# A change to a kernel

A Trainium2 kernel in raw Bass. Each change is traced through the code before it is run; then its result is given, and at the end why.

## The inputs

From the reference program:

~~~python
kernel_name = 'mk_gnn_resnorm_d2_gnn_r8_f70c3b'
~~~

The reference program's inputs, by name, type and shape:

~~~text
x: float32 [1250, 512]
src: int32 [21250]
dst: int32 [21250]
node_vec1: float32 [1250, 1]
L0_gnn_W1: float32 [512, 1024]
L0_gnn_b1: float32 [1024]
L0_gnn_W2: float32 [1024, 512]
L0_gnn_b2: float32 [512]
L0_gnn_eps: float32 [1]
L1_gnn_f_w1: float32 [64, 16]
L1_gnn_f_b1: float32 [16]
L1_gnn_f_w2: float32 [16, 16]
L1_gnn_f_b2: float32 [16]
L1_gnn_s1_w: float32 [4, 16, 512]
L1_gnn_s1_b: float32 [4, 512]
L1_gnn_b1_w: float32 [4, 16, 512]
L1_gnn_b1_b: float32 [4, 512]
L1_gnn_wq: float32 [4, 512, 512]
L1_gnn_bq: float32 [4, 512]
L1_gnn_wk: float32 [4, 512, 512]
L1_gnn_bk: float32 [4, 512]
L1_gnn_wv: float32 [4, 512, 512]
L1_gnn_bv: float32 [4, 512]
L1_gnn_wo: float32 [4, 512, 512]
L1_gnn_bo: float32 [4, 512]
L1_gnn_s2_w: float32 [4, 16, 512]
L1_gnn_s2_b: float32 [4, 512]
L1_gnn_b2_w: float32 [4, 16, 512]
L1_gnn_b2_b: float32 [4, 512]
L1_gnn_m_w1: float32 [4, 512, 512]
L1_gnn_m_b1: float32 [4, 512]
L1_gnn_m_w2: float32 [4, 512, 512]
L1_gnn_m_b2: float32 [4, 512]
~~~

## The kernel

This version passes the check below. Parts that the changes do not touch are left out, as marked.

~~~python
from contextlib import ExitStack
import numpy as np
import concourse.bass as bass
from concourse import mybir
ALU = mybir.AluOpType
ACT = mybir.ActivationFunctionType
AX = mybir.AxisListType
F32 = mybir.dt.float32
F32R = mybir.dt.float32r
BF16 = mybir.dt.bfloat16
F16 = mybir.dt.float16
I32 = mybir.dt.int32
P = 128
N = 1250
D = 512
E = 21250
H1 = 1024
L = 4
H = 4
KD = D // P
NT = -(-N // P)
NP = NT * P
ET = 125
NE = E // ET
HOT = 4
NEP = 2 * NE + 4
NOTHING = -1e30
LOWEST = -1e29
EPS = 1e-5
BANK = 512
ROUND = 12582912.0
TWO_PI = (6.28125, 0.0019353071693331003, 1.0253131677018246e-11)
GROUPS = [(0, 512), (512, 512), (1024, N - 1024)]
TILES_OF = [range(0, 4), range(4, 8), range(8, NT)]
NG = NT // 2
UNITS = [(g, h, s) for g in range(NG) for h in range(H) for s in range(2)]
def rows(t):
    return min(P, N - t * P)
ON_SCALAR = ("XT", "H", "M1", "T", "K")
ON_VECTOR = ("NB", "C1", "C2", "Y", "WO", "FS", "FB", "T", "M2", "Q", "K", "V")
STEPS = ("W", "OS", "QP", "N0", "SIN", "EXP", "AV", "S0")
MASK_PLACE = (0, 1, 2, 3, 0, 2, 3, 0, 2, 3)
HALVES = (range(0, NT // 2), range(NT // 2, NT))
def after(jobs, job, step):
    n = jobs.index(job) + 1
    return jobs[:n] + [step] + jobs[n:]
def l0_jobs():
    jobs = [("XT", t, 0) for t in range(NT)]
    jobs += [("NB", m, g) for g in range(3) for m in range(KD)]
    jobs += [("H", m, g) for g in range(3) for m in range(H1 // P)]
    for job, step in ((("H", 0, 2), "C2"), (("H", 1, 1), "C1")):
        for g in (2, 1, 0):
            jobs = after(jobs, job, (step, g, 0))
    jobs = after(jobs, ("H", 7, 0), ("SIN", 0, 0))
    jobs = after(jobs, ("H", 3, 1), ("EXP", 0, 0))
    return jobs
# ... lines 57 to 76 left out
def wo_m1_jobs():
    jobs = after(turned_and_dense("WO", "M1", "M1"), ("WO", 0, 0), ("AV", 0, 0))
    jobs = [("OS", t, 0) for t in range(2)] + jobs
    for t in range(2, NT):
        jobs.insert(jobs.index(("WO", t - 2, 0)), ("OS", t, 0))
    return after(jobs, ("M1", 1, 1), ("W", "M2", 0))
def qkv_jobs(product):
    jobs = turned_and_dense(product, "Q", "Q")
    jobs = after(jobs, ("Q", 1, 1), ("W", "K", 0))
    jobs += [("K", m, g) for g in range(3) for m in range(KD)]
    jobs = after(jobs, ("K", KD - 1, 1), ("W", "V", 0))
    jobs += [("V", t, 0) for t in range(NT)]
    jobs = after(jobs, ("V", NT - 3, 0), ("S0", 0, 0))
    for gh in range(2):
        jobs = after(jobs, ("V", 2 + gh, 0), ("QP", gh, 0))
    return jobs
def m2_last_jobs():
    return [("M2", t, 0) for t in range(NT)]
class Counts:
    def __init__(self, jobs, before=None):
        self.jobs, self.products, self.before = jobs, [], before
# ... lines 98 to 114 left out
    def eight_before(self, n):
        if n >= 8:
            return self.products[n - 8], self
        if self.before:
            return self.before.products[n - 8], self.before
        return None, self
class Now:
    def __init__(self, made, act, dve, block):
        self.made, self.act, self.dve, self.block = made, act, dve, block
def gnn_kernel(nc, x_in, src, dst, noise, W1, b1, W2, b2, eps0, f_w1, f_b1, f_w2, f_b2, s1_w, s1_b,
# ... lines 125 to 134 left out
    U = len(UNITS)
    GH = NG * H
    def now(i, eng=None):
        values = [i * per[n] + start[n] for n in range(3)]
        if eng is not None:
            values = [eng.snap(value) for value in values]
        return Now(*values, i)
    def y_stats(t):
        return 2 * t
    def n0_stats(t):
        return 2 * t + 1
    zero_now = Now(0, 0, 0, -1)
    last = now(L - 1)
    W_IN_BLOCK = {"WO": 3, "M1": 4, "M2": 5, "Q": 6, "K": 7, "V": 8}
    def w_index(kind, block):
        return 6 * block + W_IN_BLOCK[kind]
    def w_parts(kind, block):
        return (6 + KD - 1) * block + W_IN_BLOCK[kind] + 1 + (KD - 1) * (W_IN_BLOCK[kind] >= W_IN_BLOCK["WO"])
    def w_place(kind):
        return (W_IN_BLOCK[kind] + 1) % 2
    def w_loads(kind, block):
        c = W_IN_BLOCK[kind]
        return 3 * block + ((c + 1) // 2 if c % 2 else c // 2 + 1)
    x_spill = nc.dram_tensor("x_spill", (NT * P, D), F32, kind="Internal").ap()
    rec_dram = nc.dram_tensor("rec_dram", (4, 2 * P), F32, kind="Internal").ap()
    x_first = nc.dram_tensor("x_first", (NT * P, D), F32, kind="Internal").ap()
    mask_dram = nc.dram_tensor("mask_dram", (NT, P, NP), F32, kind="Internal").ap()
    with ExitStack() as ctx:
        def sb(name, shape, dt=F32):
            return ctx.enter_context(nc.sbuf_tensor(name, shape, dt))
        def sem(name):
            return ctx.enter_context(nc.semaphore(name))
# ... lines 167 to 175 left out
        small = sb("small", [P, 2, 4])
        rec = sb("rec", [P, 4, 2])
        eps1 = sb("eps1", [P, 1])
        table = sb("table", [1, NT + 1], I32)
# ... lines 180 to 182 left out
        SLAB = [("x", 20480), ("v_low", 5120), ("cond", 5024), ("q", 20480), ("kh", 40960), ("v", 20480), ("yp", 40960), ("q_parts", 4096),
                ("w", 32768), ("y", 6144), ("film", 4096), ("film_raw", 4096), ("row_bias", 6144)]
        base = -(-nc.sbuf_base // 32) * 32
        sb("slab", [P, sum(n for _, n in SLAB) // 4 + 8])
        offset = {}
        for name, size in SLAB:
            offset[name] = base
            base += size
        def at(part, plus, name, shape, dt=F32):
            return nc.alloc_sbuf_tensor_at(name, shape, dt, offset=offset[part] + plus)
# ... lines 193 to 208 left out
        s_first = at("x", 0, "s_first", [P, NP])
        rep = at("row_bias", 0, "rep", [P, 4, 2 * P])
        def s_of(u):
            n = u % 2
            return s[0:rows(n + 2 * UNITS[u][0]), n * NP:(n + 1) * NP] if u else s_first[:]
        def masked_of(u):
            n = u % 2
            return masked_s[0:rows(n + 2 * UNITS[u][0]), n, :] if u else s_first[:]
        def turn_bank(half, R):
            return ps_flat[:, (3 + 2 * half) * BANK:(3 + 2 * half) * BANK + NT // 2 * P].rearrange("p (t r) -> p t r", r=P)[:, :, 0:R]
        def sums(gh, wd):
            return ps[:, 7, gh % 2 * 2 * P:gh % 2 * 2 * P + wd]
        def turned_places(gh, half):
            first = HALVES[half][0]
            return slice(first + half * (gh % 2) * (NT // 2), first + half * (gh % 2) * (NT // 2) + NT // 2)
        y = at("y", 0, "y", [P, 3, D])
        film = at("film", 0, "film", [96, 2 * D], F32R)
        film_raw = at("film_raw", 0, "film_raw_t", [96, 2 * D])
        row_bias = at("row_bias", 0, "row_bias_t", [P, 3, D])
        relu_out = at("v", 0, "relu_out", [P, 2, D])
        counts = at("kh", 0, "counts", [P, NT, NP])
        phase = at("yp", 20480, "phase", [64, 2, N])
        xT = at("q", 0, "xT", [P, KD, N])
        x_high = at("w", 0, "x_high", [P, NT, D], F32R)
        x_low = at("x", 0, "x_low", [P, NT, D], F32R)
        mask_out = at("yp", 20480, "mask_out", [P, 2, NP])
        mask_log = at("yp", 30720, "mask_log", [P, 2, NP])
        hidden = at("kh", 0, "hidden", [P, H1 // P, N])
        w1_l0 = at("w", 20480, "w1_l0", [P, KD, H1])
        w2_l0 = at("w", 0, "w2_l0", [P, H1 // P, D])
        x1 = at("v", 0, "x1", [P, NT, D])
        iota_n = at("yp", 0, "iota_n", [P, NP], F16)
        hot = at("yp", 2560, "hot", [P, HOT, NP + P], BF16)
        idx_rows = at("yp", 14848, "idx_rows", [P, 4, ET], I32)
        idx_f = at("yp", 16896, "idx_f", [P, 4, ET])
        span = at("yp", 18944, "span", [P, 4, NT])
        tl = at("yp", 19200, "tl", [NT, 2, NE])
        tl_iota = at("yp", 20608, "tl_iota", [NT, NE])
        tl_i32 = at("yp", 21504, "tl_i32", [NT, NE], I32)
        parts = at("yp", 24896, "parts", [1, 3, NT])
        most = at("yp", 25024, "most", [1, 1])
        spans = at("yp", 24832, "spans", [P, 4])
        bounds = at("yp", 24576, "bounds", [NT, 4])
        edge_of = at("yp", 24640, "edge_of", [NT, 2])
        edge_of_i = at("yp", 24672, "edge_of_i", [NT, 2], I32)
        earlier = at("yp", 24704, "earlier", [NT, NT])
        rel = at("v", 0, "rel", [NT, 3, NE])
        emb = at("v", 0, "emb", [64, KD, N])
        edge = at("film", 0, "edge", [ET, 2, NEP])
        minus_dst = at("v", 10240, "minus_dst", [ET, NEP])
        dst_gap = at("v", 12288, "dst_gap", [ET, 2, P])
        f_mats = at("q_parts", 0, "f_mats", [64, 32])
        ps = ctx.enter_context(nc.psum_tensor("ps", [P, 8, BANK], F32))
        ps_flat = ps[:].rearrange("p b c -> p (b c)")
        idx_in, x_in_s, small_in, noise_in = sem("idx_in"), sem("x_loaded"), sem("small_in"), sem("noise_in")
        w1_in, w2_in, b2_in = sem("w1_in"), sem("w2_in"), sem("b2_in")
        consts = sem("consts")
        idx_t, tiles_s = sem("idx_transposed"), sem("edge_tables")
        bounds_ready, bounds_turned = sem("bounds_ready"), sem("bounds_turned")
        dv = sem("dve_step")
        hot_ready, hot_used = sem("hot_ready"), sem("hot_used")
        gap_ready, dst_hot_ready, minus_dst_ready = sem("dst_gap_ready"), sem("dst_hot_ready"), sem("minus_dst_ready")
        counts_out = sem("counts_out")
        cond_dve, cond_act = sem("cond_dve"), sem("cond_act")
        made = sem("product_made")
        act_out, dve_out = sem("copied_by_scalar"), sem("copied_by_vector")
        stat_s, mv_ready, rstd_ready, ve_s, biased = (
            sem("stats_made"), sem("mean_var_ready"), sem("rstd_ready"), sem("ve"), sem("bias_added"))
        x_high_done, x_split, x_whole = sem("x_high"), sem("x_split"), sem("x_whole_again")
        l0_twice, l0_ready = sem("x_twice"), sem("l0_normed")
        mask_ln, mask_dve, mask_ready, mask_saved = sem("mask_ln"), sem("mask_dve"), sem("mask_ready"), [sem(f"mask_saved_{n}") for n in range(2)]
        mask_in = [sem(f"mask_in_{n}") for n in range(4)]
        padded, tails_clear = sem("padding_cleared"), sem("tails_clear")
        w_in = [sem("w_in_first"), sem("w_in_second")]
        w_high, w_ready = sem("w_high"), sem("w_ready")
        bqk_in, mb1_in, film_in = sem("bq_bk_in"), sem("m_b1_in"), sem("film_in")
        bv_in, bo_in, mb2_in = sem("bv_in"), sem("bo_in"), sem("m_b2_in")
        film_hi, film_ready = sem("film_high"), sem("film_ready")
        q_high, q_ready = sem("q_high"), sem("q_ready")
        o_high, o_ready = sem("o_high"), sem("o_ready")
        h_high, h_ready = sem("h_high"), sem("h_ready")
        scored, masked, negm_s, exp_done = sem("scored"), sem("masked"), sem("neg_max"), sem("exp_done")
        den_s, rec_ready, rec_saved, rep_in, scaled = sem("denominator"), sem("reciprocal"), sem("reciprocal_saved"), sem("reciprocal_spread"), sem("head_scaled")
        v_high, v_ready = sem("v_high"), sem("v_ready")
        x_spilled, x_back = sem("x_spilled"), [sem(f"x_back_{t}") for t in range(NT)]
        turned, p_high, p_ready, summed, head_out = sem("turned"), sem("weights_high"), sem("weights_ready"), sem("summed"), sem("head_out")
        x1_saved, x1_in, x1_late, added, y_out, out_s = sem("x1_saved"), sem("x1_in"), sem("x1_late"), sem("x1_added"), sem("y_out"), sem("out_written")
        passed = sem("passed_waits")
        block = ctx.enter_context(nc.Block())
        EXACT = 4096
        CONSTS = 12
        QUADS_AT, BEFORE_AT = 2 ** 8, 2 ** 14
        TILES_DONE = 13
        def all_edge_tiles(engine):
            found = []
            for j in range(0, NT, 4):
                n = min(4, NT - j)
                _, packed = nc.values_load_multi_w_load_instructions(table[0:1, j:j + n], engines=(engine,), min_val=0,
                                                                     max_val=2 ** 24 - 1)
                found += packed
            return found
        def edge_tiles(eng, packed):
            first = eng.snap(packed & (QUADS_AT - 1)).with_bounds(min_val=0, max_val=NE - 1)
            quads = eng.snap((packed >> 8) & (BEFORE_AT // QUADS_AT - 1)).with_bounds(min_val=1, max_val=NE // HOT + 1)
            before = eng.snap(packed >> 14).with_bounds(min_val=0, max_val=NT * (NE // HOT + 1))
            return first, quads, before
        @block.sync
        def _(sp):
            for a, ind in enumerate((src, dst)):
                r = ind.rearrange("(t e) -> t e", e=ET)
                sp.dma_start(idx_rows[:, 2 * a, :], r[0:P]).then_inc(idx_in, 16)
                sp.dma_start(idx_rows[0:NE - P, 2 * a + 1, :], r[P:NE]).then_inc(idx_in, 16)
            sp.dma_start(x[:, 0:NT - 1, :], x_in[0:(NT - 1) * P].rearrange("(t p) d -> p t d", p=P)).then_inc(x_in_s, 16)
            sp.dma_start(x[0:rows(NT - 1), NT - 1, :], x_in[(NT - 1) * P:N]).then_inc(x_in_s, 16)
            sp.dma_start(f_mats[0:64, 0:16], f_w1[:, :]).then_inc(small_in, 16)
            sp.dma_start(f_mats[0:16, 16:32], f_w2[:, :]).then_inc(small_in, 16)
            sp.dma_start(f_bias[:, 0:1], f_b1.rearrange("(p o) -> p o", o=1)).then_inc(small_in, 16)
            sp.dma_start(f_bias[:, 1:2], f_b2.rearrange("(p o) -> p o", o=1)).then_inc(small_in, 16)
            sp.dma_start(eps1[:], eps0.rearrange("(o n) -> o n", o=1).broadcast_to([P, 1])).then_inc(small_in, 16)
            sp.dma_start(l0_bias[:], b1.rearrange("(m p) -> p m", p=P), allow_slow_non_contiguous=True).then_inc(small_in, 16)
            sp.dma_start(w1_l0[:], W1.rearrange("(k p) n -> p k n", p=P)).then_inc(w1_in, 16)
            sp.dma_start(row_bias[:, 2, :], b2.rearrange("(o n) -> o n", o=1).broadcast_to([P, D])).then_inc(b2_in, 16)
            def load_col(n, b, i, s_):
                sp.dma_start(col_bias[:, n, :], b[i].rearrange("(m p) -> p m", p=P),
                             allow_slow_non_contiguous=True).then_inc(s_, 16)
            def load_row(n, b, i, s_):
                sp.dma_start(row_bias[:, n, :], b[bass.ds(i, 1)].broadcast_to([P, D])).then_inc(s_, 16)
            def load_film(i, sw, sb_, bw, bb):
                for c, (wt, bt) in enumerate(((sw, sb_), (bw, bb))):
                    for r in range(3):
                        sp.dma_start(film_raw[32 * r:32 * r + 16, c * D:(c + 1) * D], wt[i]).then_inc(film_in, 16)
                        sp.dma_start(film_raw[32 * r + 16:32 * r + 17, c * D:(c + 1) * D], bt[bass.ds(i, 1)]).then_inc(film_in, 16)
            def load_w(kind, wt, i):
                p = w_place(kind)
                sp.dma_start(w_raw[:, p, 1, :, :], wt[i].rearrange("(k p) n -> p k n", p=P)).then_inc(w_in[p], 16)
            load_col(0, bq, 0, bqk_in)
            load_col(1, bk, 0, bqk_in)
            load_col(2, m_b1, 0, mb1_in)
            load_row(0, bv, 0, bv_in)
            load_row(1, bo, 0, bo_in)
            for t in range(NT):
                sp.wait_ge(mask_ready, t + 1)
                sp.dma_start(mask_dram[t], mask_out[:, t % 2, :]).then_inc(mask_saved[t % 2], 16)
            for n in range(2):
                sp.wait_ge(mask_saved[n], 16 * NT // 2)
            sp.dma_start(phase[0:32, 0, :], noise.rearrange("n o -> o n").broadcast_to([32, N])).then_inc(noise_in, 16)
            sp.wait_ge(padded, 2)
            load_film(0, s1_w, s1_b, b1_w, b1_b)
            sp.wait_ge(x_whole, NT)
            sp.dma_start(w2_l0[:], W2.rearrange("(k p) n -> p k n", p=P)).then_inc(w2_in, 16)
            sp.wait_ge(made, l0.end[0])
            load_w("Q", wq, 0)
            sp.wait_ge(l0_twice, 2 * NT)
            load_row(2, m_b2, 0, mb2_in)
            for t in range(NT):
                sp.wait_ge(l0_ready, t + 1)
                sp.dma_start(x_first[t * P:t * P + rows(t)], x[0:rows(t), t, :]).then_inc(x1_saved, 16)
            load_w("K", wk, 0)
            def load_mask(t):
                sp.dma_start(masks[MASK_PLACE[t]][:], mask_dram[t]).then_inc(mask_in[MASK_PLACE[t]], 16)
            def spill_x(i):
                for t in range(NT):
                    sp.wait_ge(biased, i * 2 * NT + t + 1)
                    sp.dma_start(x_spill[t * P:t * P + rows(t)], x[0:rows(t), t, :]).then_inc(x_spilled, 16)
            def reload_x(t):
                sp.dma_start(x[0:rows(t), t, :], x_spill[t * P:t * P + rows(t)]).then_inc(x_back[t], 16)
            def attention_loads(jl, c, i):
                sp.wait_ge(made, c.made + jl.made["Q", KD - 1, 2])
                load_w("V", wv, i)
                load_mask(0)
                sp.wait_ge(made, c.made + jl.made["K", KD - 1, 2])
                load_w("WO", wo, i)
                load_mask(1)
            spill_x(0)
            attention_loads(qkv0, zero_now, 0)
            def spread_reciprocals(gh, i):
                sizes = [rows(2 * (gh // H) + k) for k in range(2)]
                sp.wait_ge(rec_ready, i * U + 2 * gh + 2)
                for k, R in enumerate(sizes):
                    sp.dma_start(rec_dram[gh % 4, k * P:k * P + R].rearrange("(p o) -> p o", o=1),
                                 rec[0:R, gh % 4, k:k + 1]).then_inc(rec_saved, 16)
                sp.wait_ge(rec_saved, (i * GH + gh + 1) * 32)
                wd = sum(sizes)
                sp.dma_start(rep[:, gh % 4, 0:wd], rec_dram[gh % 4:gh % 4 + 1, 0:wd].broadcast_to([P, wd])).then_inc(rep_in, 16)
            def block_loads(c, more):
                i = c.block
                sp.wait_ge(film_ready, 2 * i + 1)
                load_film(i, s2_w, s2_b, b2_w, b2_b)
                sp.wait_ge(made, c.made)
                for t in range(2, 4):
                    load_mask(t)
                for gh in range(GH):
                    spread_reciprocals(gh, i)
                    if gh == 0:
                        reload_x(0)
                        reload_x(1)
                    for t in range(4, NT):
                        old = max(n for n in range(t) if MASK_PLACE[n] == MASK_PLACE[t])
                        last_use = UNITS.index((old // 2, H - 1, old % 2))
                        if last_use // 2 == gh:
                            sp.wait_ge(masked, i * U + last_use + 1)
                            load_mask(t)
                sp.wait_ge(turned, i * U + U)
                load_w("M1", m_w1, i)
                sp.wait_ge(head_out, i * GH + GH)
                for t in range(2, NT):
                    reload_x(t)
                if more:
                    sp.wait_ge(scaled, i * GH + GH)
                    sp.wait_ge(biased, i * 2 * NT + NT)
                    load_row(0, bv, i + 1, bv_in)
                    load_row(1, bo, i + 1, bo_in)
                    load_col(0, bq, i + 1, bqk_in)
                    load_col(1, bk, i + 1, bqk_in)
                    sp.wait_ge(film_ready, 2 * i + 2)
                    load_film(i + 1, s1_w, s1_b, b1_w, b1_b)
                sp.wait_ge(made, c.made + wo_m1.made["WO", NT - 1, 0])
                load_w("M2", m_w2, i)
                if more:
                    sp.wait_ge(made, c.made + wo_m1.made["M1", KD - 1, 2])
                    load_w("Q", wq, i + 1)
                    sp.wait_ge(biased, i * 2 * NT + 2 * NT)
                    sp.wait_ge(h_ready, (i + 1) * 3 * KD)
                    load_row(2, m_b2, i + 1, mb2_in)
                    load_col(2, m_b1, i + 1, mb1_in)
                    sp.wait_ge(made, c.made + m2_qkv.made["M2", NT - 1, 0])
                    load_w("K", wk, i + 1)
                    spill_x(i + 1)
                    attention_loads(m2_qkv, c, i + 1)
            with sp.Fori(0, L - 1) as i:
                block_loads(now(i, sp), True)
            block_loads(last, False)
            sp.wait_ge(x1_saved, 16 * NT)
            for t in (*range(2, NT), 0, 1):
                if t == 2:
                    sp.wait_ge(summed, L * GH)
                elif t == 0:
                    sp.wait_ge(h_ready, L * 3 * KD)
                sp.dma_start(x1[0:rows(t), t, :], x_first[t * P:t * P + rows(t)]).then_inc(x1_in if t >= 2 else x1_late, 16)
            for t in range(NT):
                sp.wait_ge(y_out, t + 1)
                sp.dma_start(out[t * P:t * P + rows(t)], x[0:rows(t), t, :]).then_inc(out_s, 16)
            sp.wait_ge(out_s, 16 * NT)
        @block.gpsimd
        def _(pool):
            nc.gpsimd.memset(ident[:], 0.0).then_inc(consts, 1)
            nc.gpsimd.memset(half[:], -0.5).then_inc(consts, 1)
            nc.gpsimd.memset(edge[:, 0, :], -1.0).then_inc(consts, 1)
            nc.gpsimd.memset(edge[:, 1, :], -1.0).then_inc(consts, 1)
            pool.wait_ge(consts, 4)
            nc.gpsimd.affine_select(out=ident_r[:], in_=ident[:], compare_op=ALU.not_equal, fill=1.0, base=0,
                                    pattern=[[-1, P]], channel_multiplier=1).then_inc(consts, 1)
            nc.gpsimd.iota(iota_n[:], [[1, NP]], base=0, channel_multiplier=0,
                           allow_small_or_imprecise_dtypes=True).then_inc(consts, 1)
            nc.gpsimd.iota(tl_i32[:], [[1, NE]], base=0, channel_multiplier=0).then_inc(consts, 1)
            nc.gpsimd.iota(edge_of_i[:], [[P, 2]], base=0, channel_multiplier=P).then_inc(consts, 1)
            nc.gpsimd.memset(earlier[:], 1.0).then_inc(consts, 1)
            pool.wait_ge(consts, CONSTS - 3)
            nc.gpsimd.affine_select(out=earlier[:], in_=earlier[:], compare_op=ALU.is_gt, fill=0.0, base=0,
                                    pattern=[[1, NT]], channel_multiplier=-1).then_inc(consts, 1)
            nc.gpsimd.memset(minus_one[:], -1.0).then_inc(consts, 1)
            nc.gpsimd.iota(freq[:, 0:1].bitcast(I32), [[0, 1]], base=1, channel_multiplier=1).then_inc(consts, 1)
            def rstd_of(t, n):
                R = rows(t)
                pool.wait_ge(mv_ready, n + 1)
                pool.sem_inc(passed)
                nc.gpsimd.tensor_scalar(ve[0:R, t:t + 1], mv[0:R, t, 1:2], EPS, None, ALU.add).then_inc(ve_s, 1)
                pool.wait_ge(ve_s, n + 1)
                nc.gpsimd.tensor_tensor(rstd[0:R, t:t + 1], ve[0:R, t:t + 1], half[0:R, :], ALU.pow).then_inc(rstd_ready, 1)
            def split_film(n):
                pool.wait_ge(film_in, (n + 1) * 12 * 16)
                pool.sem_inc(passed)
                nc.gpsimd.tensor_copy(film[:], film_raw[:]).then_inc(film_hi, 1)
                pool.wait_ge(film_hi, n + 1)
                nc.gpsimd.tensor_tensor(film[64:96, :], film_raw[64:96, :], film[64:96, :].bitcast(F32),
                                        ALU.subtract).then_inc(film_ready, 1)
                pool.wait_ge(film_ready, n + 1)
            nc.gpsimd.memset(film_raw[:], 0.0).then_inc(padded, 1)
            pool.wait_ge(padded, 1)
            nc.gpsimd.affine_select(out=film_raw[0:32, 0:D], in_=film_raw[0:32, 0:D], compare_op=ALU.not_equal, fill=1.0,
                                    base=-17, pattern=[[0, D]], channel_multiplier=1).then_inc(padded, 1)
            pool.wait_ge(made, l0.made["NB", KD - 1, 2])
            pool.wait_ge(x_in_s, 32)
            pool.wait_ge(b2_in, 16)
            for t in range(NT):
                xt = x[0:rows(t), t, :]
                nc.gpsimd.tensor_tensor(xt, x_low[0:rows(t), t, :].bitcast(F32), x_high[0:rows(t), t, :].bitcast(F32),
                                        ALU.add).then_inc(x_whole, 1)
            for t in range(NT):
                xt = x[0:rows(t), t, :]
                if t == 0:
                    pool.wait_ge(x_whole, NT)
                nc.gpsimd.tensor_tensor(xt, xt, xt, ALU.add).then_inc(l0_twice, 1)
                pool.wait_ge(l0_twice, 2 * t + 1)
                nc.gpsimd.tensor_tensor(xt, xt, row_bias[0:rows(t), 2, :], ALU.add).then_inc(l0_twice, 1)
            split_film(0)
            for t in range(NT):
                rstd_of(t, y_stats(t))
                rstd_of(t, n0_stats(t))
            def add_bias(t, jl, c, row):
                R = rows(t)
                pool.wait_ge(dve_out, c.dve + jl.dve_out["FS", t, 0])
                nc.gpsimd.tensor_tensor(x[0:R, t, :], x[0:R, t, :], row_bias[0:R, row, :], ALU.add).then_inc(biased, 1)
            pool.wait_ge(x1_saved, 16 * NT)
            pool.wait_ge(bo_in, 16)
            for t in range(NT):
                add_bias(t, qkv0, zero_now, 1)
            def q_part(gh, i):
                g, h = gh // H, gh % H
                wd = rows(2 * g) + rows(2 * g + 1)
                pool.wait_ge(q_high, i * GH + gh + 1)
                nc.gpsimd.tensor_tensor(q_parts[:, gh % 2, 1, 0:wd], q[:, h, g * 2 * P:g * 2 * P + wd],
                                        q_parts[:, gh % 2, 0, 0:wd].bitcast(F32), ALU.subtract).then_inc(q_ready, 1)
            def reciprocals(gh, i):
                g = gh // H
                for k in range(2):
                    R = rows(2 * g + k)
                    pool.wait_ge(exp_done, i * U + 2 * gh + k + 1)
                    pool.sem_inc(passed)
                    nc.gpsimd.tensor_scalar(small[0:R, k, 3:4], small[0:R, k, 2:3], 0.5, None, ALU.max).then_inc(den_s, 1)
                    pool.wait_ge(den_s, i * U + 2 * gh + k + 1)
                    nc.gpsimd.tensor_tensor(rec[0:R, gh % 4, k:k + 1], small[0:R, k, 3:4], minus_one[0:R, :],
                                            ALU.pow).then_inc(rec_ready, 1)
            def scale_head_output(gh, i):
                g, h = gh // H, gh % H
                wd = rows(2 * g) + rows(2 * g + 1)
                pool.wait_ge(head_out, i * GH + gh + 1)
                pool.wait_ge(rep_in, (i * GH + gh + 1) * 16)
                outputs = q[:, h, g * 2 * P:g * 2 * P + wd]
                nc.gpsimd.tensor_tensor(outputs, outputs, rep[:, gh % 4, 0:wd], ALU.mult).then_inc(scaled, 1)
            def pool_attention(i):
                for gh in range(GH):
                    reciprocals(gh, i)
                    if gh + 2 < GH:
                        q_part(gh + 2, i)
                    if gh >= 3:
                        scale_head_output(gh - 3, i)
                scale_head_output(GH - 3, i)
            def split_head_outputs(t, i):
                tile = slice(t * P, t * P + rows(t))
                pool.wait_ge(o_high, i * NT + t + 1)
                nc.gpsimd.tensor_tensor(kh[:, 1, :, tile], q[:, :, tile], kh[:, 0, :, tile].bitcast(F32),
                                        ALU.subtract).then_inc(o_ready, 1)
            def pool_block(c, more):
                i = c.block
                pool.wait_ge(made, c.made)
                split_film(2 * i + 1)
                pool_attention(i)
                pool.wait_ge(mb2_in, i * 16 + 16)
                split_head_outputs(0, i)
                split_head_outputs(1, i)
                for t in range(NT + 1):
                    if t == 1:
                        scale_head_output(GH - 2, i)
                        scale_head_output(GH - 1, i)
                    if t + 2 < NT:
                        split_head_outputs(t + 2, i)
                    if t < NT:
                        rstd_of(t, (2 * i + 2) * NT + t)
                    if t >= 1:
                        add_bias(t - 1, wo_m1, c, 2)
                if more:
                    pool.wait_ge(made, c.made + wo_m1.made["FB", NT - 1, 0])
                    split_film(2 * i + 2)
                    pool.wait_ge(bo_in, i * 16 + 32)
                    for t in range(NT + 1):
                        if t < NT:
                            rstd_of(t, (2 * i + 3) * NT + t)
                        if t >= 1:
                            add_bias(t - 1, m2_qkv, c, 1)
                    for gh in range(2):
                        q_part(gh, i + 1)
            for gh in range(2):
                q_part(gh, 0)
            with pool.Fori(0, L - 1) as i:
                pool_block(now(i, pool), True)
            pool_block(last, False)
            for t in (*range(2, NT), 0, 1):
                R = rows(t)
                if t == 2:
                    pool.wait_ge(x1_in, 16 * (NT - 2))
                elif t == 0:
                    pool.wait_ge(x1_late, 32)
                pool.wait_ge(biased, 2 * L * NT)
                nc.gpsimd.tensor_tensor(x[0:R, t, :], x[0:R, t, :], x1[0:R, t, :], ALU.add).then_inc(added, 1)
            for t in range(NT):
                rstd_of(t, (2 * L + 1) * NT + t)
        @block.scalar
        def _(act):
            for t in range(NT):
                R = rows(t)
                act.wait_ge(made, l0.made["XT", t, 0])
                nc.scalar.copy(xT[:, :, t * P:t * P + R],
                               ps[:, l0.bank["XT", t, 0], :].rearrange("p (k r) -> p k r", r=P)[:, :, 0:R]).then_inc(act_out, 1)
            act.wait_ge(x_in_s, 32)
            for R, t0, t1 in ((P, 0, NT - 1), (rows(NT - 1), NT - 1, NT)):
                nc.scalar.copy(x_high[0:R, t0:t1, :], x[0:R, t0:t1, :]).then_inc(x_high_done, 1)
            act.wait_ge(tiles_s, TILES_DONE)
            act.wait_ge(minus_dst_ready, 1)
            def dst_hots(j, t, quad):
                for m in range(2):
                    nc.scalar.activation(dst_gap[:, m, :], iota_n[0:ET, j * P:(j + 1) * P], ACT.Abs,
                                         bias=minus_dst[:, bass.ds(t + HOT - 2 + m, 1)]).then_inc(gap_ready, 1)
                act.wait_ge(hot_used, quad * HOT + HOT)
                act.wait_ge(gap_ready, quad * 2 + 2)
                nc.scalar.activation(hot[0:ET, HOT - 2:HOT, NP:NP + P], dst_gap[:], ACT.Relu, bias=1.0,
                                     scale=-1.0).then_inc(dst_hot_ready, 1)
                act.wait_ge(dst_hot_ready, quad + 1)
                act.sem_inc(passed)
            column = act.alloc_register("column")
            def counts_copy(j, tiles_before):
                act.reg_mov(column, j * P)
                at_column = act.snap(column).with_bounds(min_val=0, max_val=NP - P)
                act.wait_ge(hot_used, tiles_before * HOT + HOT)
                nc.scalar.copy(counts[:, :, bass.ds(at_column, P)],
                               ps_flat[:, BANK * 3 * (j % 2):BANK * 3 * (j % 2) + NP].rearrange("p (i d) -> p i d", d=P)
                               ).then_inc(counts_out, 1)
            for j, packed in enumerate(all_edge_tiles(mybir.EngineType.Activation)):
                first, quads, before = edge_tiles(act, packed)
                dst_hots(j, first, before)
                if j:
# ... lines 630 to 655 left out
            def q_part(gh, i, queries_out=None):
                g, h = gh // H, gh % H
                wd = rows(2 * g) + rows(2 * g + 1)
                if gh < 2:
                    act.wait_ge(dve_out, queries_out)
                else:
                    act.wait_ge(scored, i * U + 2 * gh - 2)
                nc.scalar.copy(q_parts[:, gh % 2, 0, 0:wd], q[:, h, g * 2 * P:g * 2 * P + wd]).then_inc(q_high, 1)
            def split_head_outputs(t, i):
                R = rows(t)
                act.wait_ge(scaled, i * GH + (t // 2 + 1) * H)
                nc.scalar.copy(kh[:, 0, :, t * P:t * P + R], q[:, :, t * P:t * P + R]).then_inc(o_high, 1)
            def exp(u, i):
                g, h, k = UNITS[u]
                R = rows(2 * g + k)
                act.wait_ge(negm_s, i * U + u + 1)
                if u >= 2:
                    act.wait_ge(rec_ready, i * U + u - 1)
                act.sem_inc(passed)
                to = s_first[:] if u == 0 else s[0:R, bass.ds(p_place + (u % 2) * NP, NP)]
                nc.scalar.activation(to, masked_of(u), ACT.Exp, bias=small[0:R, u % 2, 1:2],
                                     accum_out=small[0:R, u % 2, 2:3]).then_inc(exp_done, 1)
            def products(jl, c, norm):
                for kind, a, b in jl.jobs:
# ... lines 680 to 694 left out
                    elif kind in ON_SCALAR:
                        act.wait_ge(made, c.made + jl.made[kind, a, b])
                        bank = ps[:, jl.bank[kind, a, b], :]
                        if kind == "T":
                            R = rows(a)
# ... lines 700 to 718 left out
            def attention(c):
                i = c.block
                for u, (g, h, k) in enumerate(UNITS):
                    gh = u // 2
                    if k == 1 and gh + 2 < GH:
                        q_part(gh + 2, i)
                    R = rows(2 * g + k)
# ... lines 726 to 747 left out
        def _(dve):
            step = [0]
            def chain(ins):
                step[0] += 1
                ins.then_inc(dv, 1)
                dve.wait_ge(dv, step[0])
# ... lines 754 to 759 left out
            for a, R in ((0, P), (1, NE - P)):
                chain(nc.vector.tensor_reduce(spans[0:R, 2 * a:2 * a + 1], idx_f[0:R, 2 + a, :], AX.X, ALU.min))
                chain(nc.vector.tensor_reduce(spans[0:R, 2 * a + 1:2 * a + 2], idx_f[0:R, 2 + a, :], AX.X, ALU.max))
                for n in (2 * a, 2 * a + 1):
                    nc.vector.tensor_copy(span[0:R, n, :], spans[0:R, n:n + 1].broadcast_to([R, NT])).then_inc(tiles_s, 1)
            dve.wait_ge(idx_t, 1)
            nc.vector.tensor_copy(edge[:, 0, 0:NE], ps[0:ET, 0, 0:NE]).then_inc(tiles_s, 1)
# ... lines 767 to 799 left out
            def hots(j, t, n):
                for m in range(HOT):
                    dve.wait_ge(hot_used, n + m + 1)
                    src_hot = nc.vector.tensor_scalar(hot[0:ET, m, 0:NP], iota_n[0:ET],
                                                      edge[:, 0, bass.ds(t + m, 1)], None, ALU.is_equal)
                    if m < HOT - 2:
                        nc.vector.tensor_scalar(hot[0:ET, m, NP:NP + P], iota_n[0:ET, j * P:(j + 1) * P],
                                                edge[:, 1, bass.ds(t + m, 1)], None, ALU.is_equal).then_inc(hot_ready, 1)
                    else:
                        src_hot.then_inc(hot_ready, 1)
            for j, packed in enumerate(all_edge_tiles(mybir.EngineType.DVE)):
                first, quads, before = edge_tiles(dve, packed)
                with dve.Fori(0, quads) as k:
# ... lines 813 to 815 left out
            for t in range(NT):
                R = rows(t)
                nc.vector.tensor_tensor(x_low[0:R, t, :], x[0:R, t, :], x_high[0:R, t, :].bitcast(F32),
                                        ALU.subtract).then_inc(x_split, 1)
            def stats_begin(t):
                nc.vector.bn_stats(stat6[0:rows(t), t, :], x[0:rows(t), t, :]).then_inc(stat_s, 1)
            def stats_end(t, n):
                R = rows(t)
                dve.wait_ge(stat_s, n + 1)
                dve.sem_inc(passed)
                nc.vector.bn_aggr(mv[0:R, t, :], stat6[0:R, t, :]).then_inc(mv_ready, 1)
            def stats(t, n):
                stats_begin(t)
                stats_end(t, n)
            def mask_tile(t):
                if t == 0:
                    dve.wait_ge(counts_out, NT + 2)
                if t >= 2:
                    dve.wait_ge(mask_saved[t % 2], 16 * (t // 2))
                nc.vector.tensor_scalar(mask_log[:, t % 2, :], counts[:, t, :], 1.0, None, ALU.max).then_inc(mask_dve, 1)
                nc.vector.tensor_scalar(mask_out[:, t % 2, :], counts[:, t, :], 0.5, NOTHING, ALU.is_lt,
                                        ALU.mult).then_inc(mask_dve, 1)
                dve.wait_ge(mask_dve, 2 * t + 2)
                dve.wait_ge(mask_ln, t + 1)
                nc.vector.tensor_tensor(mask_out[:, t % 2, :], mask_out[:, t % 2, :], mask_log[:, t % 2, :],
                                        ALU.add).then_inc(mask_ready, 1)
# ... lines 842 to 857 left out
            def silu():
                dve.wait_ge(dve_out, l0.dve_out["C1", 2, 0])
                dve.sem_inc(cond_dve, 1)
                dve.wait_ge(cond_act, 3)
                chain(nc.vector.tensor_scalar(emb[0:16, 1, :], emb[0:16, 1, :], 1.0, None, ALU.add))
                chain(nc.vector.reciprocal(emb[0:16, 1, :], emb[0:16, 1, :]))
                nc.vector.tensor_tensor(emb[0:16, 2, :], emb[0:16, 0, :], emb[0:16, 1, :], ALU.mult).then_inc(cond_dve, 1)
                chain(nc.vector.memset(emb[0:32, 3, :], 1.0))
            def condition_parts():
                dve.wait_ge(dve_out, l0.dve_out["C2", 2, 0])
                nc.vector.tensor_copy(cond[0:32, :], emb[0:32, 3, :]).then_inc(cond_dve, 1)
                dve.wait_ge(cond_dve, 5)
                nc.vector.tensor_copy(cond[64:96, :], emb[0:32, 3, :]).then_inc(cond_dve, 1)
                nc.vector.tensor_tensor(cond[32:64, :], emb[0:32, 3, :], cond[0:32, :].bitcast(F32),
                                        ALU.subtract).then_inc(cond_dve, 1)
                dve.wait_ge(cond_dve, 7)
# ... lines 874 to 900 left out
            def v_low_part(t, i):
                dve.wait_ge(v_high, i * NT + t + 1)
                R = rows(t)
                nc.vector.tensor_tensor(v_low[0:R, t, :], v_sum[0:R, t, :], v[0:R, t, :].bitcast(F32),
                                        ALU.subtract).then_inc(v_ready, 1)
            def weights_low(u, i):
                gh, k = u // 2, u % 2
                R = rows(2 * (gh // H) + k)
                for half in range(2):
                    places = turned_places(gh, half)
                    dve.wait_ge(p_high, (i * U + u) * 2 + half + 1)
                    nc.vector.tensor_tensor(pT[:, 1, places, k * P:k * P + R], turn_bank(half, R),
                                            pT[:, 0, places, k * P:k * P + R].bitcast(F32), ALU.subtract).then_inc(p_ready, 1)
            def mask(u, i):
                g, h, k = UNITS[u]
                t = 2 * g + k
                R = rows(t)
# ... lines 918 to 930 left out
            def head_output(gh, i):
                g, h = gh // H, gh % H
                wd = rows(2 * g) + rows(2 * g + 1)
                dve.wait_ge(summed, i * GH + gh + 1)
                nc.vector.tensor_copy(q[:, h, g * 2 * P:g * 2 * P + wd], sums(gh, wd)).then_inc(head_out, 1)
            def products(jl, c, norm):
                before = (norm + 1) * NT
                for kind, a, b in jl.jobs:
                    R = rows(a) if kind in ("Y", "N0", "T", "V", "WO", "M2") else P
# ... lines 940 to 946 left out
                    if kind == "AV":
                        head_output(GH - 1, c.block)
                        continue
                    if kind == "S0":
# ... lines 951 to 1027 left out
            def last_norm(t):
                R = rows(t)
                dve.wait_ge(rstd_ready, (2 * L + 1) * NT + t + 1)
                nc.vector.tensor_scalar(x[0:R, t, :], x[0:R, t, :], mv[0:R, t, 0:1], rstd[0:R, t:t + 1],
                                        ALU.subtract, ALU.mult).then_inc(y_out, 1)
            def norm_tile(jl, c, n, a, n_next):
                R = rows(a)
# ... lines 1035 to 1049 left out
            def attention(c):
                i = c.block
                for u, (g, h, k) in enumerate(UNITS):
                    R = rows(2 * g + k)
# ... lines 1054 to 1076 left out
        def _(pe):
            mm = nc.tensor.matmul
            def bank_of(jl, key, c):
                old, its = jl.eight_before(jl.products.index(key))
                if old in its.dve_out:
                    pe.wait_ge(dve_out, c.dve + its.dve_out[old])
                elif old is not None:
                    pe.wait_ge(act_out, c.act + its.act_out[old])
                return ps[:, jl.bank[key], :]
# ... lines 1086 to 1097 left out
            def turn_x(t):
                R = rows(t)
                bank = bank_of(l0, ("XT", t, 0), zero_now)
                for k in range(KD):
                    mine = nc.tensor.transpose(bank[:, k * P:k * P + R], x[0:R, t, k * P:(k + 1) * P], ident[0:R, 0:R])
                mine.then_inc(made, 1)
            for t in range(4):
                turn_x(t)
            pe.wait_ge(bounds_ready, 1)
            for a, (value, onto) in enumerate(((0, ident), (1, ident), (1, earlier))):
                mine = mm(ps[0:1, 7, a * NT:(a + 1) * NT], bounds[:, value:value + 1], onto[0:NT, 0:NT], start=True, stop=True)
            mine.then_inc(bounds_turned, 1)
# ... lines 1110 to 1117 left out
                def quad(q, first):
                    n = q * HOT
                    for m in range(HOT):
                        pe.wait_ge(hot_ready, n + m + 1)
                        if m == HOT - 2:
                            pe.wait_ge(dst_hot_ready, q + 1)
                        for i in range(NT):
                            c0 = place * 3 * BANK + i * P
                            mine = mm(ps_flat[:, c0:c0 + P], hot[0:ET, m, i * P:(i + 1) * P], hot[0:ET, m, NP:NP + P],
                                      start=first and m == 0 and i % 4 == 0, stop=True, skip_group_check=True)
                        mine.then_inc(hot_used, 1)
# ... lines 1129 to 1131 left out
            pe.sem_inc(counts_out, 2)
            for j, packed in enumerate(all_edge_tiles(mybir.EngineType.PE)):
                _, quads, before = edge_tiles(pe, packed)
                count_block(j, j % 2, quads, before)
            pe.wait_ge(counts_out, NT + 2)
            pe.wait_ge(x_high_done, 2)
            def neighbour_sums(left, right):
                for kind, a, b in l0.jobs:
                    if kind == "NB":
                        c0, cn = GROUPS[b]
                        bank = bank_of(l0, (kind, a, b), zero_now)
                        for n in range(2):
                            for k in range(NT):
                                R = rows(k)
# ... lines 1146 to 1178 left out
            PARTS = ((1, 0), (0, 1), (0, 0))
            def three_passes(to, left, right, first=True, final=True):
                for n, (a, b) in enumerate(PARTS):
                    mine = mm(to, left(a), right(b), start=first and n == 0, stop=final and n == 2)
                return mine
            def scores(u, i):
                g, h, k = UNITS[u]
                R = rows(2 * g + k)
                gh = u // 2
                if k == 0:
                    pe.wait_ge(q_ready, i * GH + gh + 1)
                if u >= 1:
                    pe.wait_ge(masked, i * U + u)
                for b, (c0, cn) in enumerate(((0, 512), (512, 512), (1024, 256))):
                    mine = three_passes(ps[0:R, b, 0:cn], lambda n: q_parts[:, gh % 2, n, k * P:k * P + R],
                                        lambda n: kh[:, n, h, c0:c0 + cn])
                mine.then_inc(scored, 1)
            def weigh(gh, part, i):
                g, h = gh // H, gh % H
                wd = rows(2 * g) + rows(2 * g + 1)
                weights = (i * U + 2 * gh + 1) * 2 + part + 1
                pe.wait_ge(p_high, weights)
                if part == 0:
                    if gh == 0:
                        pe.wait_ge(v_ready, i * NT + NT)
                    if gh >= 1:
                        pe.wait_ge(head_out, i * GH + gh)
                place = turned_places(gh, part).start - HALVES[part][0]
                for n, (a, b) in enumerate(((1, 0), (0, 0), (0, 1))):
                    if b == 1:
                        pe.wait_ge(p_ready, weights)
                    for t in HALVES[part]:
                        left = (v, v_low)[a][:, t, h * P:(h + 1) * P]
                        mine = mm(sums(gh, wd), left, pT[:, b, place + t, 0:wd], start=(n == 0 and t == 0),
                                  stop=(n == 2 and t == NT - 1))
                if part == 1:
                    mine.then_inc(summed, 1)
            def products(jl, c, norm):
                for kind, a, b in jl.jobs:
                    if kind == "AV":
                        for part in range(2):
                            weigh(GH - 1, part, c.block)
                    if kind == "S0":
                        pe.wait_ge(dve_out, c.dve + jl.dve_out["V", NT - 4, 0])
# ... lines 1223 to 1226 left out
                    if kind == "WO" and a == 2:
                        pe.wait_ge(head_out, c.block * GH + GH)
                    bank = bank_of(jl, (kind, a, b), c)
                    if kind in ("FS", "FB"):
                        R = rows(a)
# ... lines 1232 to 1237 left out
                    elif kind == "Y":
                        R = rows(a)
# ... lines 1240 to 1245 left out
                    elif kind == "T":
                        R = rows(a)
# ... lines 1248 to 1261 left out
                    else:
                        R = rows(a)
# ... lines 1264 to 1275 left out
            def attention(c):
                i = c.block
                pe.wait_ge(dve_out, c.dve)
                for u, (g, h, k) in enumerate(UNITS):
                    R = rows(2 * g + k)
# ... lines 1281 to 1284 left out
                    pe.wait_ge(exp_done, i * U + u + 1)
                    for half, tiles in enumerate(HALVES):
                        turn = turn_bank(half, R)
                        if u >= 1:
# ... lines 1289 to 1305 left out
_INS = ['x', 'src', 'dst', 'node_vec1', 'L0_gnn_W1', 'L0_gnn_b1', 'L0_gnn_W2', 'L0_gnn_b2', 'L0_gnn_eps',
# ... lines 1307 to 1310 left out
def kernel(**inputs):
# ... lines 1312 to 1317 left out
    for name in _INS:
        a = _np.ascontiguousarray(inputs[name])
        arrays[f"in_{name}_dram"] = a
        args.append(nc.dram_tensor(f"in_{name}_dram", a.shape, _mybir.dt.from_np(a.dtype), kind="ExternalInput").ap())
    args.append(nc.dram_tensor("out_dram", (N, D), F32, kind="ExternalOutput").ap())
# ... lines 1323 to 1326 left out
~~~

## The check

Each version is built for the chip and then run in the instruction-level simulator with its race detector on. The run must end, and the outputs must be finite and agree with the reference within bounds. A version can fail by a data race, a semaphore race, a deadlock, NaN or inf, wrong values, a read of memory that it has not written, or a refusal by the build. The simulator fills memory that was never written with NaN and refuses most reads of bytes that still belong to an earlier tile.

## Change 1, to the kernel above

~~~diff
--- before.py
+++ after.py
@@ -381,14 +381,15 @@
                 load_mask(1)
             spill_x(0)
             attention_loads(qkv0, zero_now, 0)
-            def spread_reciprocals(gh, i):
-                sizes = [rows(2 * (gh // H) + k) for k in range(2)]
+            def save_reciprocals(gh, i):
                 sp.wait_ge(rec_ready, i * U + 2 * gh + 2)
-                for k, R in enumerate(sizes):
+                for k in range(2):
+                    R = rows(2 * (gh // H) + k)
                     sp.dma_start(rec_dram[gh % 4, k * P:k * P + R].rearrange("(p o) -> p o", o=1),
                                  rec[0:R, gh % 4, k:k + 1]).then_inc(rec_saved, 16)
+            def spread_reciprocals(gh, i):
+                wd = rows(2 * (gh // H)) + rows(2 * (gh // H) + 1)
                 sp.wait_ge(rec_saved, (i * GH + gh + 1) * 32)
-                wd = sum(sizes)
                 sp.dma_start(rep[:, gh % 4, 0:wd], rec_dram[gh % 4:gh % 4 + 1, 0:wd].broadcast_to([P, wd])).then_inc(rep_in, 16)
             def block_loads(c, more):
                 i = c.block
@@ -398,7 +399,9 @@
                 for t in range(2, 4):
                     load_mask(t)
                 for gh in range(GH):
-                    spread_reciprocals(gh, i)
+                    save_reciprocals(gh, i)
+                    if gh >= 1:
+                        spread_reciprocals(gh - 1, i)
                     if gh == 0:
                         reload_x(0)
                         reload_x(1)
@@ -413,6 +416,8 @@
                 sp.wait_ge(head_out, i * GH + GH)
                 for t in range(2, NT):
                     reload_x(t)
+                    if t == 5:
+                        spread_reciprocals(GH - 1, i)
                 if more:
                     sp.wait_ge(scaled, i * GH + GH)
                     sp.wait_ge(biased, i * 2 * NT + NT)
@@ -558,7 +563,7 @@
                 split_head_outputs(0, i)
                 split_head_outputs(1, i)
                 for t in range(NT + 1):
-                    if t == 1:
+                    if t == 5:
                         scale_head_output(GH - 2, i)
                         scale_head_output(GH - 1, i)
                     if t + 2 < NT:
~~~

### Trace

**Step 1. The hunks.**
- Hunk 1: `spread_reciprocals` is split. `save_reciprocals` waits on `rec_ready` and issues two DMAs `rec` → `rec_dram` (`rec_saved`). `spread_reciprocals` waits on `rec_saved` and issues one DMA `rec_dram` → `rep` (`rep_in`).
- Hunk 2: in the `gh` loop on SP, save(gh) is followed by spread(gh−1).
- Hunk 3: spread(GH−1) moves behind `sp.wait_ge(head_out, i * GH + GH)` and `reload_x(5)`.
- Hunk 4: on Pool, `scale_head_output(GH - 2)` and `(GH - 1)` move from t == 1 to t == 5. They touch `q`, `rep`, `head_out`, `rep_in` and `scaled`.

Constants: NT = 10, NG = 5, H = 4, GH = 20, U = 40.

**Step 2. `rec_saved` before the change.** Each save issues two DMAs, each with `.then_inc(rec_saved, 16)`. The wait `(i * GH + gh + 1) * 32` came directly after them, with no other save issued. For i = 0, gh = 0 the threshold 32 was the total of everything issued. For gh = 1 it was 64 of 64. Each wait needed every issued increment.

**Step 3. `rec_saved` after the change, block i = 0.**
- gh = 0: SP waits for `rec_ready` ≥ 2 and issues A0 and A1 into `rec_dram[0]`, issued total 32. No wait on `rec_saved` follows. `reload_x(0)` and `reload_x(1)` increment `x_back`.
- gh = 1: SP waits for `rec_ready` ≥ 4 and issues B0 and B1 into `rec_dram[1]`, issued total 64. Then spread(0) runs `sp.wait_ge(rec_saved, 32)` and reads `rec_dram[0, 0:256]`.
- gh = 10: the issued total is 352, and spread(9) waits for 320.
- gh = 19: the issued total is 640, and spread(18) waits for 608.
- spread(19) waits for 640 of 640, which is exact.

Can 32 at spread(0) be reached without both A0 and A1? It can be reached by A0+A1, A0+B0, A1+B1 or B0+B1, or by partial counts of several DMAs.

The Trainium skill, page "DMA: Bandwidth & Descriptors", states that HWDGE completion is not FIFO per issuing engine. It also states that with two DMAs in flight on one semaphore, early increments of the later one can fill the count awaited for the earlier one.

**Step 4. Does another chain order A0 and A1 ahead of B0 and B1?** B is issued after `rec_ready` ≥ 4. That count comes from Pool's `reciprocals(1, 0)`, which waits on `exp_done` ≥ 3 and ≥ 4 and on `den_s`. In between, `q_part(2)` waits on `q_high`. ScalarE's `exp` waits on `negm_s` and `rec_ready`.

The only printed wait on `rec_saved` is the one in `spread_reciprocals`. The only reader of `rep_in` is `scale_head_output`, first called at gh = 3. A's completion therefore reaches no instruction ahead of B's issue.

The wait at spread(0) is one that different increments can meet. It is present on every schedule, because save(1) precedes spread(0) in SP's program order. If it passes on B's increments, the read of `rec_dram[0]` is unordered against A's writes, but the wait itself is met first.

**Step 5. `rep_in`.** Pool waits for `(i * GH + gh + 1) * 16` before scaling head gh. Could spread(gh+1) fill the count for spread(gh)?
- scale(0) comes after `reciprocals(3)` in Pool's order and waits for 16.
- spread(1) is issued after save(2), which needs `rec_ready` ≥ 6, from `reciprocals(2)`.
- Nothing printed makes spread(1) wait for spread(0) to land, so both can be outstanding at that wait.

The same wait stands in the unchanged code, but there spread(gh) was issued ahead of save(gh+1), and SP waited for save(gh+1) before it issued spread(gh+1). This remains open and lies later than step 4, since it needs `reciprocals(3)`.

**Step 6. Reuse of `rec[:, gh % 4]`.** `reciprocals(4)` overwrites slot 0, which save(0) read. In Pool's order it follows scale(0), which waits for `rep_in` ≥ 16, from spread(0), which waits on `rec_saved` ≥ 32. The chain exists but passes through the ambiguous wait of step 4, so it adds no earlier fault.

**Step 7. Reuse of `rep[:, gh % 4]`.** spread(4) overwrites slot 0, which scale(0) reads. It is now issued after save(5), that is after `rec_ready` ≥ 12, later than before (≥ 10). Pool passes `pool.wait_ge(den_s, …)` in `reciprocals(4)` after issuing scale(0). The move only lengthens the distance.

`rep` aliases `row_bias` rows 0 and 1: 4·256·4 = 4096 bytes, which equals two rows of 2048 bytes. `load_row(0, bv, i + 1)` sits behind `sp.wait_ge(scaled, i * GH + GH)`, which needs scale(19) and therefore spread(19). That wait closes the alias.

**Step 8. Deadlock inside the `gh` loop?** Pool at iteration gh runs `reciprocals(gh)` and then scale(gh−3), which needs spread(gh−3). That spread is issued after save(gh−2), which needs `reciprocals(gh−2)`, already done.

After the loop, scale(17) needs spread(17), issued after save(18). The mask waits on `masked` ≥ last_use+1 concern units of the current gh, whose `rec_ready` SP has already passed. No cycle appears here.

**Step 9. The tail: spread(19) behind `head_out` ≥ 20.** `head_output(19)` runs at job "AV", which `wo_m1_jobs` places after ("WO", 0, 0), itself after OS 0, 1 and 2.
- OS t on ScalarE waits for `scaled` ≥ (t//2+1)·4, which is 4 for t = 0 and 1, and 8 for t = 2.
- Pool has reached `scaled` = 18 by the end of `pool_attention`.
- Pool's `split_head_outputs(0..2)` wait only on `o_high`.

So AV can run, `head_out` reaches 20, and SP issues reloads 2 to 5 and spread(19).

**Step 10. Scales at t == 5.** With `scaled` = 18, OS t runs for t ≤ 7 (needs 16). OS 8 and OS 9 need 20. Pool iterations t = 0..4 call split(2..6), `rstd_of(0..4)` and `add_bias(0..3)` before the scales.

`rstd_of(4)` needs the statistics after WO 4. OS 8 is inserted before ("WO", 6), and WO 4 precedes it. `add_bias(3)` waits on `dve_out` of ("FS", 3). Its position relative to WO 6 and to ScalarE's blocked OS 8 is set in `turned_and_dense` and `products`, which are left out, so a cycle here is neither shown nor excluded. It would arise at the end of block 0, after gh = 1.

Scale(18) and scale(19) write `q[:, 2:4, 1024:1250]`, which tiles 8 and 9 read only after `scaled` ≥ 20.

**Step 11. Legality.** No new tensors, shapes or engines appear. wd is 256, or 128+98 = 226 for g = 4, as before.

**Step 12. Forecast.** The first fault is `sp.wait_ge(rec_saved, 32)` at spread(0) in block 0. Four DMAs have been issued on the semaphore, the threshold covers two, and no line orders them (steps 3 and 4). It recurs at later heads on every schedule. The unordered read of `rec_dram` follows from it, and the possible cycle of step 10 lies later. The run is expected to stop on a semaphore race.

Verdict before the run: it fails with a semaphore race (chance of passing: 8 in 100).

### Result

The version failed with a semaphore race.

~~~text
SemaphoreRace: SP (I-275) waits for semaphore $169 reciprocal_saved >= 32, which can be met by SP (I-259) (incremented it to 16), SP (I-260) (incremented it to 32) and also by SP (I-266) (incremented it to 48), SP (I-267) (incremented it to 64): on hardware the wait may pass after either.
~~~

## Trying a fix

Steps 3 and 4 found it: I-259/I-260 are save(0), I-266/I-267 are save(1), and spread(0) awaits 32 on shared `reciprocal_saved`. Two alternating semaphores separate adjacent heads. Step 5 left `rep_in` open; four semaphores, one per `rep` slot, close the same overlap there.

~~~diff
--- before.py
+++ after.py
@@ -289,5 +289,7 @@
         h_high, h_ready = sem("h_high"), sem("h_ready")
         scored, masked, negm_s, exp_done = sem("scored"), sem("masked"), sem("neg_max"), sem("exp_done")
-        den_s, rec_ready, rec_saved, rep_in, scaled = sem("denominator"), sem("reciprocal"), sem("reciprocal_saved"), sem("reciprocal_spread"), sem("head_scaled")
+        den_s, rec_ready, scaled = sem("denominator"), sem("reciprocal"), sem("head_scaled")
+        rec_saved = [sem(f"reciprocal_saved_{n}") for n in range(2)]
+        rep_in = [sem(f"reciprocal_spread_{n}") for n in range(4)]
         v_high, v_ready = sem("v_high"), sem("v_ready")
         x_spilled, x_back = sem("x_spilled"), [sem(f"x_back_{t}") for t in range(NT)]
@@ -387,9 +389,9 @@
                     R = rows(2 * (gh // H) + k)
                     sp.dma_start(rec_dram[gh % 4, k * P:k * P + R].rearrange("(p o) -> p o", o=1),
-                                 rec[0:R, gh % 4, k:k + 1]).then_inc(rec_saved, 16)
+                                 rec[0:R, gh % 4, k:k + 1]).then_inc(rec_saved[gh % 2], 16)
             def spread_reciprocals(gh, i):
                 wd = rows(2 * (gh // H)) + rows(2 * (gh // H) + 1)
-                sp.wait_ge(rec_saved, (i * GH + gh + 1) * 32)
-                sp.dma_start(rep[:, gh % 4, 0:wd], rec_dram[gh % 4:gh % 4 + 1, 0:wd].broadcast_to([P, wd])).then_inc(rep_in, 16)
+                sp.wait_ge(rec_saved[gh % 2], (i * (GH // 2) + gh // 2 + 1) * 32)
+                sp.dma_start(rep[:, gh % 4, 0:wd], rec_dram[gh % 4:gh % 4 + 1, 0:wd].broadcast_to([P, wd])).then_inc(rep_in[gh % 4], 16)
             def block_loads(c, more):
                 i = c.block
@@ -539,5 +541,5 @@
                 wd = rows(2 * g) + rows(2 * g + 1)
                 pool.wait_ge(head_out, i * GH + gh + 1)
-                pool.wait_ge(rep_in, (i * GH + gh + 1) * 16)
+                pool.wait_ge(rep_in[gh % 4], (i * (GH // 4) + gh // 4 + 1) * 16)
                 outputs = q[:, h, g * 2 * P:g * 2 * P + wd]
                 nc.gpsimd.tensor_tensor(outputs, outputs, rep[:, gh % 4, 0:wd], ALU.mult).then_inc(scaled, 1)
~~~

Save(gh+2) follows spread(gh)'s wait in SP order, and spread(gh+4) follows scale(gh)'s wait through `rec_ready`. GH = 20 gives ten and five uses per block, so thresholds continue across blocks. Four semaphores are added net. The main risk is the cycle of step 10, which rests on left-out job order; another is a left-out use of either old semaphore name. Chance of passing: 72 in 100.

The patched version passed the check.

The run confirms that the split semaphores clear the reported race and that the build and simulated run end with right values; the patched version was not run on a chip. It cures the fault: it adds no wait, keeps all four hunks and the overlap of save(gh) with spread(gh−1), and spends four more semaphores. The `rep_in` split was never tested alone, so its need is unproven. The forecast's worry over the cycle of step 10 did not come true.

## Why change 1 failed

The rule comes from the Trainium skill, "DMA: Bandwidth & Descriptors": HWDGE completion is not FIFO per issuing engine, so a later DMA's increments can fill an earlier one's count. Before the change the wait directly followed its own two DMAs, and its threshold equalled everything issued on `rec_saved`.

A chip could be harmed too: by that page the wait can pass early, and the broadcast can then read `rec_dram[0]` before save(0) has landed (not run on a chip).

The trace in hindsight. Steps 3 and 4 decided it and hold. In the printed code `rec_saved` is awaited only in `spread_reciprocals` and `rep_in` only in `scale_head_output`, so nothing there orders the first save ahead of the second. Step 3's 352/320, 640/608 and 640/640 recount correctly.

Step 5's doubt on `rep_in` was not reached by the failing run. The patched version splits it into four semaphores, and whether that split was needed alone is not run. Step 10 rested on left-out `turned_and_dense` and `products`; the patched version keeps `t == 5` and the late spread, and it passed, so that cycle does not arise in the simulator.

To carry over. When a change delays a wait on a DMA semaphore past the issue of further DMAs on that semaphore, compare the threshold with the total issued at that point. A threshold below the total can be met by the later DMAs unless something orders them after the wait or after the DMAs it counts. Where nothing does, restore such an order, raise the threshold to the total issued, or give the transfers in flight together separate semaphores.
